# A change to a kernel

A Trainium2 kernel in raw Bass. Each change is traced through the code before it is run; then its result is given, and at the end why.

## The inputs

From the reference program:

~~~python
kernel_name = 'mk_vit_tower_postln_d2_tok_img768_r4_09508d'
~~~

The reference program's inputs, by name, type and shape:

~~~text
x: float32 [64, 3, 112, 112]
L0_tok_curve: int32 [256, 2]
L0_tok_proj_w: float32 [192, 3]
L0_tok_proj_b: float32 [192]
L0_attn_Win: float32 [768, 192]
L0_attn_conv_w: float32 [384, 1, 7]
L0_attn_conv_b: float32 [384]
L0_attn_Wx: float32 [448, 384]
L0_attn_A_log: float32 [384, 32]
L0_attn_D: float32 [384]
L0_attn_Wout: float32 [192, 384]
L0_attn_ln_g: float32 [192]
L0_attn_ln_b: float32 [192]
L0_ffn_weight: float32 [192, 192]
L1_attn_ln_g: float32 [192]
L1_attn_ln_b: float32 [192]
L1_attn_W_in: float32 [192, 384]
L1_attn_b_in: float32 [384]
L1_attn_W_conv: float32 [384, 1, 4]
L1_attn_b_conv: float32 [384]
L1_attn_W_xp: float32 [384, 208]
L1_attn_b_xp: float32 [208]
L1_attn_W_dt: float32 [384, 16]
L1_attn_b_dt: float32 [16]
L1_attn_W_us: float32 [16, 192]
L1_attn_b_us: float32 [192]
L1_attn_W_out: float32 [384, 192]
L1_attn_b_out: float32 [192]
L1_ffn_gate_weight: float32 [8, 192]
L1_ffn_gate_bias: float32 [8]
L1_ffn_w1: float32 [8, 128, 192]
L1_ffn_w2: float32 [8, 192, 128]
L1_ffn_w3: float32 [8, 128, 192]
L1_ffn_sw1: float32 [128, 192]
L1_ffn_sw2: float32 [192, 128]
L1_ffn_sw3: float32 [128, 192]
~~~

## The kernel

This version passes the check below. Parts that the changes do not touch are left out, as marked.

~~~python
import concourse.bass as bass
from concourse import mybir
from contextlib import ExitStack
import numpy as np
F32, BF16, I32 = mybir.dt.float32, mybir.dt.bfloat16, mybir.dt.int32
ALU, ACT, AX = mybir.AluOpType, mybir.ActivationFunctionType, mybir.AxisListType
IMAGES, CH, SIDE = 64, 3, 112
L, DM, DI, DS = 256, 192, 384, 32
TAPS0, TAPS1, N16 = 7, 4, 16
E, INTER = 8, 128
PAIR = 2
TOK = PAIR * L
UNITS = IMAGES // PAIR
TILES = TOK // 128
KC, KM = 96, DM // 96
CI = DI // 128
NG = 2
GROUPS = DS // NG
BLOCKS = GROUPS * CI
NA, NX = 2, 3
LAG = 2
ROUTE_OPS, SETUP_DVE, SETUP_ACT = 29, 16, 2
LOG_MAX = 88.0
PAD = TAPS0 - 1
EPS = 1e-5
BIG = 3.0e38
def columns(widths):
    at, start = {}, 0
    for name, w in widths:
        at[name] = (start, w)
        start += w
    return at, start
W128, N128 = columns([
    ("ident", 128), ("wx_bc", CI * 192), ("wx_d", CI * DI), ("wout", CI * DM), ("wo_x", 2 * DM),
    ("wxp", CI * DM), ("wsd", CI * 48), ("w2", (E + 1) * DM), ("a_log", CI * DS), ("cw0", CI * TAPS0),
    ("cb0", CI), ("dskip", CI), ("b_in", CI), ("cw1", CI * TAPS1), ("cb1", CI), ("part", 1), ("m1", 1),
    ("m2", 1), ("pw", CH * DM), ("pb", DM), ("gbias", E), ("ones", 128), ("b_out", DM), ("b_dt", 1),
    ("b_ds", 1), ("k", L), ("w_us", DM), ("lt4", 16), ("lt8", 64), ("half", TILES), ("eps", TILES)])
W96, N96 = columns([
    ("win", KM * 2 * DI), ("ffn", KM * DM), ("w_in", KM * DI), ("wo_y", KM * DM), ("gate", KM * E),
    ("w1", KM * (E + 1) * INTER), ("w3", KM * (E + 1) * INTER), ("g0", KM), ("b0", KM), ("g1", KM),
    ("b1", KM), ("by1", KM), ("by2", KM)])
POST = ["outproj", "res1", "norm1", "x1T", "ffn", "res2", "norm2", "prenorm", "xnT", "w_in", "conv1",
        "gate1", "xd", "dt", "decay", "states", "y1", "w_out", "res3", "norm3", "x3T", "gate", "route", "cwT"] + \
       [f"expert{e}" for e in range(E + 1)] + ["experts_end", "norm4"]
PRE = ["gather", "embed", "norm0", "x0T", "xz0", "xz1", "xz2", "xc_end", "bc", "bc_low", "delta0", "delta1", "delta2"]
def side_plan():
    plan = {b: [] for b in range(BLOCKS)}
    first, last = 3, BLOCKS - 4
    steps = [("post", s) for s in POST] + [("pre", s) for s in PRE]
    for n, s in enumerate(steps):
        plan[first + n * (last - first) // (len(steps) - 1)].append(s)
    return plan
PLAN = side_plan()
TAIL_BLOCK = 2
class Unit:
    def __init__(self, n, parity):
        self.n, self.parity = n, parity
        self.has_previous = not isinstance(n, int) or n > 0
    def nth(self, per_unit, k):
        return self.n * per_unit + k
    def before(self, per_unit, k):
        return self.n * per_unit + (k - per_unit)
def build(nc, x, curve, p128, p96, sel, sel_e, out, units=UNITS):
    ctx = ExitStack()
    with ctx:
        def sb(name, shape, dt=F32):
            return ctx.enter_context(nc.sbuf_tensor(name, shape, dt))
        def sem(name):
            return ctx.enter_context(nc.semaphore(name))
        w128, w96 = sb("w128", [128, N128]), sb("w96", [KC, N96])
        sel_sb, sel_e_sb = sb("sel_sb", [96, DS, 128], BF16), sb("sel_e_sb", [3 * E, E, 128], BF16)
        row_hot, col_hot = sb("row_hot", [SIDE, L]), sb("col_hot", [SIDE, L])
        diag_d = sb("diag_d", [128, CI, 128])
        def p(name, rows=128, **dims):
            a, w = W128[name]
            v = w128[0:rows, a:a + w]
            return v.rearrange("p (a b) -> p a b", **dims) if dims else v
        def q(name, **dims):
            a, w = W96[name]
            v = w96[:, a:a + w]
            return v.rearrange("p (a b) -> p a b", **dims) if dims else v
# ... lines 83 to 89 left out
        ktab, w_us, lt4, lt8, half, eps = p("k", N16), p("w_us", N16), p("lt4", a=4), p("lt8", a=8), p("half"), p("eps")
        win, ffn_w, w_in, wo_y = q("win", a=KM), q("ffn", a=KM), q("w_in", a=KM), q("wo_y", a=KM)
        gate_w, w1, w3 = q("gate", a=KM), q("w1", a=KM), q("w3", a=KM)
        g0, b0, g1, b1, by1, by2 = (q(n) for n in ("g0", "b0", "g1", "b1", "by1", "by2"))
        decay = sb("decay", [128, NA, NG, TOK])
        drive = sb("drive", [128, NX, NG, TOK])
        bc_rep = sb("bc_rep", [128, 2, 2, NG, TOK])
# ... lines 97 to 109 left out
        S = sb("S", [128, 7, TOK])
        gt_ = sb("gt_", [128, 308])
        cwT = sb("cwT", [3 * E, TOK], BF16)
# ... lines 113 to 125 left out
        y = [ctx.enter_context(nc.psum_tensor(f"y{c}", [128, TOK], F32)) for c in range(CI)]
        rep = ctx.enter_context(nc.psum_tensor("rep", [128, TOK], F32))
        T = [ctx.enter_context(nc.psum_tensor(f"T{c}", [128, TOK], F32)) for c in range(4)]
        def two(bank):
            return T[bank][:, 0:2 * DM].rearrange("p (a d) -> p a d", a=2)
        class Signal:
            def __init__(self, name, per_unit, step=1):
                self.sem, self.per_unit, self.step = sem(name), per_unit * step, step
            def of(self, unit, k=None):
                return self.sem, unit.nth(self.per_unit, self.per_unit if k is None else k * self.step)
            def before(self, unit):
                return self.sem, unit.nth(self.per_unit, 0)
        loaded, setup_act, setup_dve = sem("loaded"), sem("setup_act"), sem("setup_dve")
# ... lines 139 to 179 left out
        def run_units(eng, prologue, body, epilogue):
            prologue(Unit(0, 0))
            def one(n, parity):
                body(Unit(n, parity), Unit(n - 1, 1 - parity) if not isinstance(n, int) or n > 0 else None,
                     Unit(n + 1, 1 - parity) if not isinstance(n, int) or n < units - 1 else None)
            one(0, 0)
            one(1, 1)
            if units > 4:
                with eng.Fori(1, units // 2 - 1) as j:
                    one(j * 2, 0)
                    one(j * 2 + 1, 1)
            if units > 2:
                one(units - 2, 0)
                one(units - 1, 1)
            epilogue(Unit(units - 1, 1))
        def halves(ap):
            return ap.rearrange("p (b t) -> p b t", b=PAIR)
        def twice(ap):
            return ap.unsqueeze(1).broadcast_to([ap.shape[0], PAIR, L])
        def on_pool(b):
            return b % CI == 1
        def drives(b):
            pool = sum(on_pool(i) for i in range(b + 1))
            return b + 1 - pool, pool
        def rep_jobs(b):
            return [(i // NG, i % NG) for i in ((0, 1), (2,), (3,))[b % CI]]
        def rep_target(U, W, b):
            g = b // CI + 1
            return (U, g) if g < GROUPS else (W, 0)
        @block.sync
        def _(sp):
# ... lines 211 to 216 left out
            def load_images(W):
                if W.has_previous:
                    sp.wait_ge(*gather_pe.before(W))
                sp.dma_start(img[:, :, :], x[bass.ds(W.n * (PAIR * CH), PAIR * CH), :, :].rearrange(
                    "c h w -> h c w")).then_inc(img_in.sem, 16)
            def store(V):
                sp.wait_ge(*post_norm.of(V))
                sp.dma_start(out[bass.ds(V.n * TOK, TOK), :].rearrange("(k p) d -> p k d", p=128),
                             xs[:, :, :]).then_inc(out_done.sem, 16)
            def body(U, V, W):
                if W:
                    load_images(W)
                if V:
                    store(V)
            run_units(sp, load_images, body, store)
            sp.wait_ge(out_done.sem, 16 * units)
        @block.tensor
        def _(pe):
            mm = nc.tensor.matmul
            rep_reader = [None]
            def transposes(src, banks, done):
                for c in range(KM):
                    for k in range(TILES):
                        last = nc.tensor.transpose(T[banks[c]][0:KC, k * 128:(k + 1) * 128],
                                                   src[:, k, c * KC:(c + 1) * KC], ident)
                    last.then_inc(done.sem, 1)
            def token_major(dst, k, pairs, signal):
                for n, (lhs, rhs) in enumerate(pairs):
                    last = mm(dst[:, k % 2, :], lhs, rhs, start=(n == 0), stop=(n == len(pairs) - 1))
                if k % 2:
                    last.then_inc(signal.sem, 1)
            def tok(k):
                return slice(k * 128, (k + 1) * 128)
            def outproj(V):
                pe.wait_ge(*gated.of(V))
                for k in range(TILES):
                    token_major(two(k // 2), k, [(act1[:, c, tok(k)], wout[:, c, :]) for c in range(CI)], outproj_pe)
            def post_transpose(n, src, norm):
                def step(V):
                    pe.wait_ge(*post_norm.of(V, TILES * norm))
                    transposes(src, (2, 3), post_tp)
                return step
            def ffn(V):
                pe.wait_ge(*post_xT.of(V, KM))
                for k in range(TILES):
                    token_major(two(k // 2), k, [(xT[:, c, tok(k)], ffn_w[:, c, :]) for c in range(KM)], ffn_pe)
            def w_in_step(V):
                pe.wait_ge(*post_xT.of(V, 2 * KM))
                for m in range(CI):
                    for c in range(KM):
                        last = mm(T[m][:, :], w_in[:, c, m * 128:(m + 1) * 128], xT[:, c, :],
                                  start=(c == 0), stop=(c == KM - 1))
                    last.then_inc(w_in_pe.sem, 1)
            def xd(V):
                pe.wait_ge(*conv1_dve.of(V))
                for c in range(CI):
                    last = mm(T[3][0:48, :], wsd[:, c, :], act1[:, c, :], start=(c == 0), stop=(c == CI - 1))
                last.then_inc(xd_pe.sem, 1)
                for half_ in range(KM):
                    for c in range(CI):
                        mm(T[half_][0:KC, :], wxp[:, c, half_ * KC:(half_ + 1) * KC], act1[:, c, :],
                           start=(c == 0), stop=False, skip_group_check=True)
            def y1(V):
                pe.wait_ge(*states_dve.of(V))
                for half_ in range(KM):
                    mm(T[half_][0:KC, :], w_us[:, half_ * KC:(half_ + 1) * KC], s_v,
                       start=False, stop=True, skip_group_check=True).then_inc(y1_pe.sem, 1)
            def w_out(V):
                pe.wait_ge(*y1_act.of(V))
                for k in range(TILES):
                    token_major(two(2 + k // 2), k,
                                [(y1T[:, c, tok(k)], wo_y[:, c, :]) for c in range(KM)] +
                                [(act1[:, 1 + c, tok(k)], wo_x[:, c, :]) for c in range(2)] +
                                [(ones, b_out)], w_out_pe)
            def gate(V):
                pe.wait_ge(*post_xT.of(V))
                for k in range(TILES):
                    for c in range(KM):
                        last = mm(T[0][:, k * E:(k + 1) * E], xT[:, c, tok(k)], gate_w[:, c, :],
                                  start=(c == 0), stop=(c == KM - 1))
                last.then_inc(gate_pe.sem, 1)
            def cw_transpose(V):
                pe.wait_ge(*route_dve.of(V))
                for k in range(TILES):
                    last = nc.tensor.transpose(T[0][0:3 * E, tok(k)], cws[:, k, :], ident)
                last.then_inc(cwT_pe.sem, 1)
            def down(V, e):
                if e < E:
                    pe.wait_ge(*expert_scaled.of(V, e + 1))
                else:
                    pe.wait_ge(*expert_hid.of(V))
                for k in range(TILES):
                    last = mm(two(2 + k // 2)[:, k % 2, :], hid[:, e % 2, tok(k)], w2[:, e, :],
                              start=(e == 0 and k % 2 == 0), stop=(e == E), skip_group_check=True)
                last.then_inc(expert_down.sem, 1)
            def expert(e):
                def step(V, U, b):
                    if e == 0:
# ... lines 315 to 317 left out
                    for i, w in ((0, w1), (1, w3)):
                        if i and e:
                            pe.wait_ge(*expert_hid.of(V, 2 * e))
                        for c in range(KM):
                            last = mm(T[i][:, :], w[:, c, e * INTER:(e + 1) * INTER], xT[:, c, :],
                                      start=(c == 0), stop=(c == KM - 1))
                        last.then_inc(expert_up.sem, 1)
                    if e < E:
                        if rep_reader[0]:
                            pe.wait_ge(*rep_reader[0])
                        elif U:
                            pe.wait_ge(*rep_out.of(*rep_done(U, b)))
                        mm(rep[:, :], sel_e_sb[:, e, :], cwT[:, :], start=True, stop=True).then_inc(crep_mm.sem, 1)
                        rep_reader[0] = crep_out.of(V, e + 1)
                    if e:
                        down(V, e - 1)
                return step
            def experts_end(V):
                down(V, E)
            def gather(W, V):
                pe.wait_ge(*img_in.of(W))
                if W.has_previous:
                    pe.wait_ge(*delta_dve.before(W))
                if V:
                    pe.wait_ge(*res_dve.of(V))
                for ch in range(CH):
                    for b in range(PAIR):
                        last = mm(T[ch][0:SIDE, b * L:(b + 1) * L], img[:, b * CH + ch, :], row_hot[:, :],
                                  start=True, stop=True)
                    last.then_inc(gather_pe.sem, 1)
            def embed(W):
                pe.wait_ge(*gather_dve.of(W))
                for k in range(TILES):
                    token_major(two((3, 0)[k // 2]), k, [(masked[:, ch, tok(k)], pw[:, ch, :]) for ch in range(CH)],
                                embed_pe)
            def x0T(W):
                pe.wait_ge(*pre_norm.of(W))
                transposes(xn, (2, 3), pre_tp)
            def xz(m):
                def step(W):
# ... lines 358 to 362 left out
                    for i in range(2):
                        for c in range(KM):
                            last = mm(T[i][:, :], win[:, c, i * DI + m * 128:i * DI + (m + 1) * 128], xT[:, c, :],
                                      start=(c == 0), stop=(c == KM - 1))
                        last.then_inc(xz_pe.sem, 1)
                return step
            def bc(W):
                pe.wait_ge(*xz_dve.of(W))
                for i in range(2):
                    for c in range(CI):
                        last = mm(T[i][0:96, :], wx_bc[:, c, i * 96:(i + 1) * 96], xc[:, c, :],
                                  start=(c == 0), stop=(c == CI - 1))
                    last.then_inc(bc_pe.sem, 1)
            def delta_step(m):
                def step(W):
                    if m == 2:
                        pe.wait_ge(*bc_dve.of(W, 2))
                    bank = (2, 3, 0)[m]
                    for c in range(CI):
                        last = mm(T[bank][:, :], wx_d[:, c, m * 128:(m + 1) * 128], xc[:, c, :],
                                  start=(c == 0), stop=(c == CI - 1))
                    last.then_inc(delta_pe.sem, 1)
                return step
            post = {"outproj": outproj, "x1T": post_transpose(0, xs, 1), "ffn": ffn, "xnT": post_transpose(1, xn, 3),
                    "w_in": w_in_step, "xd": xd, "y1": y1, "w_out": w_out, "x3T": post_transpose(2, xs, 4),
                    "gate": gate, "cwT": cw_transpose, "experts_end": experts_end}
            experts = {f"expert{e}": expert(e) for e in range(E + 1)}
            pre = {"embed": embed, "x0T": x0T, "xz0": xz(0), "xz1": xz(1), "xz2": xz(2), "bc": bc,
                   "delta0": delta_step(0), "delta1": delta_step(1), "delta2": delta_step(2)}
            def replicate(unit, g, i, s):
                n = 4 * g + 2 * i + s
                if n == 0:
                    pe.wait_ge(*bc_dve.of(unit))
                if rep_reader[0]:
                    pe.wait_ge(*rep_reader[0])
                    rep_reader[0] = None
                elif n or unit.has_previous:
                    pe.wait_ge(*rep_out.of(unit, n))
                mm(rep[:, :], sel_sb[:, NG * g + s, :], bc_st[:, unit.parity, i, :], start=True,
                   stop=True).then_inc(rep_mm.sem, 1)
            def rep_done(U, b):
                return U, 4 * (b // CI + 1) + (2, 3, 4)[b % CI]
            def add_up(U, b):
                g, c = b // CI, b % CI
                if g == 0:
                    if U.has_previous:
                        pe.wait_ge(*gated.before(U))
                    mm(y[c][:, :], diag_d[:, c, :], xc[:, c, :], start=True, stop=False,
                       skip_group_check=True).then_inc(diag_in.sem, 1)
                pe.wait_ge(*weighted.of(U, b + 1))
                for s in range(NG):
                    last = mm(y[c][:, :], ident, drive[:, b % NX, s, :], start=False,
                              stop=(g == GROUPS - 1 and s == NG - 1), skip_group_check=True)
                last.then_inc(summed.sem, 1)
            def first_group(W):
                for i in range(2):
                    for s in range(NG):
                        replicate(W, 0, i, s)
            def prologue(W):
                pe.wait_ge(setup_dve, SETUP_DVE)
                pe.wait_ge(setup_act, SETUP_ACT)
                pe.wait_ge(loaded, 5 * 16)
                gather(W, None)
                for s in PRE:
                    if s in pre:
                        pre[s](W)
                first_group(W)
            def side(kind, s, U, V, W, b):
                if kind == "post" and V:
                    if s in experts:
                        experts[s](V, U, b)
                    elif s in post:
                        post[s](V)
                if kind == "pre" and W:
                    if s == "gather":
                        gather(W, V)
                    elif s in pre:
                        pre[s](W)
            def body(U, V, W):
                for b in range(BLOCKS):
                    unit, g = rep_target(U, W, b)
                    if unit:
                        for i, s in rep_jobs(b):
                            replicate(unit, g, i, s)
                    if b >= LAG:
                        add_up(U, b - LAG)
                    elif V:
                        add_up(V, BLOCKS + b - LAG)
                    for kind, s in PLAN[b]:
                        side(kind, s, U, V, W, b)
            def epilogue(V):
                for b in range(BLOCKS - LAG, BLOCKS):
                    add_up(V, b)
                rep_reader[0] = rep_out.of(V)
                for s in POST:
                    side("post", s, None, V, None, 0)
            run_units(pe, prologue, body, epilogue)
        @block.scalar
        def _(act):
            f = nc.scalar.activation
            def post_evacuate(n, scale=None, bias=None):
                def step(V):
                    for c in range(KM):
                        act.wait_ge(*post_tp.of(V, KM * n + c + 1))
                        if scale is None:
                            f(xT[:, c, :], T[2 + c][0:KC, :], ACT.Copy).then_inc(post_xT.sem, 1)
                        else:
                            f(xT[:, c, :], T[2 + c][0:KC, :], ACT.Identity, scale=scale[:, c:c + 1],
                              bias=bias[:, c:c + 1]).then_inc(post_xT.sem, 1)
                return step
            def w_in_step(V):
                for m in range(CI):
                    act.wait_ge(*w_in_pe.of(V, m + 1))
                    f(convin[:, m, :, PAD:], halves(T[m][:, :]), ACT.Identity,
                      bias=b_in[:, m:m + 1]).then_inc(w_in_act.sem, 1)
            def conv1(V):
                for m in range(CI):
                    act.wait_ge(*conv1_dve.of(V, CI * (TAPS1 - 1) + m + 1))
                    f(th[:, m, :], act1[:, m, :], ACT.Tanh).then_inc(conv1_act.sem, 1)
            def xd(V):
                act.wait_ge(*xd_pe.of(V))
                f(s_e, T[3][0:N16, :], ACT.Abs, bias=b_dt).then_inc(xd_act.sem, 1)
                f(s_x, T[3][0:N16, :], ACT.Identity, bias=b_dt).then_inc(xd_act.sem, 1)
                f(s_ds, T[3][32:48, :], ACT.Identity, bias=b_ds[32:48, :]).then_inc(xd_act.sem, 1)
                act.wait_ge(*xd_act.of(V, 1))
                f(s_e, s_e, ACT.Exp, scale=-1.0).then_inc(xd_act.sem, 1)
                act.wait_ge(*xd_act.of(V, 4))
                f(s_dt, s_e, ACT.Ln, bias=1.0).then_inc(xd_act.sem, 1)
            def decay_step(V):
                act.wait_ge(*dt_dve.of(V, 3))
                f(s_x, s_dt, ACT.Exp, scale=-1.0).then_inc(decay_act.sem, 1)
                f(halves(s_az)[:, :, 1:], halves(s_dt)[:, :, 1:], ACT.Exp, scale=-1.0).then_inc(decay_act.sem, 1)
                f(s_e, s_dt, ACT.Exp, scale=-0.5).then_inc(decay_act.sem, 1)
                act.wait_ge(*dt_dve.of(V))
                f(s_p, s_k, ACT.Exp, scale=-1.0).then_inc(decay_act.sem, 1)
                f(s_t, s_dt, ACT.Tanh, scale=0.5).then_inc(decay_act.sem, 1)
                f(s_k, s_k, ACT.Tanh, scale=0.5).then_inc(decay_act.sem, 1)
            def y1(V):
                for c in range(KM):
                    act.wait_ge(*y1_pe.of(V, c + 1))
                    f(y1T[:, c, :], T[c][0:KC, :], ACT.Identity, bias=by1[:, c:c + 1]).then_inc(y1_act.sem, 1)
            def gate(V):
                act.wait_ge(*gate_pe.of(V))
                f(r_score, T[0][:, 0:TILES * E], ACT.Tanh, scale=0.5).then_inc(gate_act.sem, 1)
            def cw_transpose(V):
                act.wait_ge(*cwT_pe.of(V))
                f(cwT[:, :], T[0][0:3 * E, :], ACT.Copy).then_inc(cwT_act.sem, 1)
            def expert(e):
                def step(V):
                    act.wait_ge(*expert_up.of(V, 2 * e + 1))
                    f(th[:, e % 3, :], T[0][:, :], ACT.Tanh).then_inc(expert_tanh.sem, 1)
                    if e < E:
                        act.wait_ge(*crep_mm.of(V, e + 1))
                        if e >= 2:
                            act.wait_ge(*expert_scaled.of(V, e - 1))
                        f(crep[:, e % 2, :], rep[:, :], ACT.Copy).then_inc(crep_out.sem, 1)
                return step
            def x0T(W):
                for c in range(KM):
                    act.wait_ge(*pre_tp.of(W, c + 1))
                    f(xT[:, c, :], T[2 + c][0:KC, :], ACT.Identity, scale=g0[:, c:c + 1],
                      bias=b0[:, c:c + 1]).then_inc(pre_xT.sem, 1)
            def tanh_xc(W, m):
                act.wait_ge(*xz_dve.of(W, 9 * m + TAPS0))
                f(th[:, 1, :], xc[:, m, :], ACT.Tanh).then_inc(xz_act.sem, 1)
            def xz(m):
                def step(W):
                    act.wait_ge(*xz_pe.of(W, 2 * m + 1))
                    f(convin[:, m, :, PAD:], halves(T[0][:, :]), ACT.Copy).then_inc(xz_act.sem, 1)
                    act.wait_ge(*xz_pe.of(W, 2 * m + 2))
                    f(th[:, 0, :], T[1][:, :], ACT.Tanh).then_inc(xz_act.sem, 1)
                    tanh_xc(W, m)
                return step
            def bc(W):
                for i in range(2):
                    act.wait_ge(*bc_pe.of(W, i + 1))
                    f(hi16[:, i, :], T[i][0:96, :], ACT.Copy).then_inc(bc_act.sem, 1)
            def bc_low(W):
                for i in range(2):
                    act.wait_ge(*bc_dve.of(W, i + 1))
                    f(hi16[:, i, :], low[:, i, :], ACT.Copy).then_inc(bc_act.sem, 1)
            def delta_step(m):
# ... lines 545 to 554 left out
                return step
            post = {"x1T": post_evacuate(0), "xnT": post_evacuate(1, g1, b1), "w_in": w_in_step, "conv1": conv1,
                    "xd": xd, "decay": decay_step, "y1": y1, "x3T": post_evacuate(2), "gate": gate,
                    "cwT": cw_transpose, **{f"expert{e}": expert(e) for e in range(E + 1)}}
            pre = {"x0T": x0T, "xz0": xz(0), "xz1": xz(1), "xz2": xz(2), "bc": bc, "bc_low": bc_low,
                   "delta0": delta_step(0), "delta1": delta_step(1), "delta2": delta_step(2)}
            def copy_rep(unit, g, i, s):
                n = 4 * g + 2 * i + s
                act.wait_ge(*rep_mm.of(unit, n + 1))
                if g >= 2 or unit.has_previous:
                    act.wait_ge(*weighted.of(unit, CI * (g - 1)))
                f(bc_rep[:, g % 2, i, s, :], rep[:, :], ACT.Copy).then_inc(rep_out.sem, 1)
            def decays(U, b):
                g, c = b // CI, b % CI
                if b == 0:
                    act.wait_ge(*delta_dve.of(U))
                if b >= NA or U.has_previous:
                    act.wait_ge(*scanned.of(U, b + 1 - NA))
                for s in range(NG):
                    n = NG * g + s
                    last = f(halves(decay[:, b % NA, s, :])[:, :, 1:], halves(delta[:, U.parity, c, :])[:, :, 1:],
                             ACT.Exp, scale=a_neg[:, c, n:n + 1])
                last.then_inc(decay_ready.sem, 1)
            def prologue(W):
                act.wait_ge(loaded, 5 * 16)
                al = w128[:, W128["a_log"][0]:W128["a_log"][0] + CI * DS]
                act.wait_ge(setup_dve, 3)
                f(al, al, ACT.Exp).then_inc(setup_act, 1)
                fw = w96[:, W96["ffn"][0]:W96["ffn"][0] + KM * DM]
                f(fw, fw, ACT.Sign).then_inc(setup_act, 1)
                act.wait_ge(setup_dve, SETUP_DVE)
                for s in PRE:
                    if s in pre:
                        pre[s](W)
                for i in range(2):
                    for s in range(NG):
                        copy_rep(W, 0, i, s)
            def body(U, V, W):
                for b in range(BLOCKS):
                    decays(U, b)
                    unit, g = rep_target(U, W, b)
                    if unit:
                        for i, s in rep_jobs(b):
                            copy_rep(unit, g, i, s)
                    for kind, s in PLAN[b]:
                        if kind == "post" and V and s in post:
                            post[s](V)
                        if kind == "pre" and W and s in pre:
                            pre[s](W)
            def epilogue(V):
                for s in POST:
                    if s in post:
                        post[s](V)
            run_units(act, prologue, body, epilogue)
        @block.vector
        def _(dve):
            v = nc.vector
            def norm_stats(unit, src, stat, before):
                for k in range(TILES):
                    v.bn_stats(stats[:, k, :], src[:, k, :]).then_inc(stat.sem, 1)
                dve.wait_ge(*stat.of(unit, before + TILES))
                v.memset(spare[:, :], 0.0)
                for k in range(TILES):
                    v.bn_aggr(mv[:, k, :], stats[:, k, :]).then_inc(stat.sem, 1)
            def norm_apply(unit, dst, src, rst, norm, n):
                dve.wait_ge(*rst.of(unit, 2 * n + 2))
                for k in range(TILES):
                    v.tensor_scalar(dst[:, k, :], src[:, k, :], mv[:, k, 0:1], rstd[:, k:k + 1], ALU.subtract,
                                    ALU.mult).then_inc(norm.sem, 1)
            def res1(V):
                if V.has_previous:
                    dve.wait_ge(*out_done.before(V))
                for b in range(2):
                    dve.wait_ge(*outproj_pe.of(V, b + 1))
                    v.scalar_tensor_tensor(xs[:, 2 * b:2 * b + 2, :], h0[:, V.parity, 2 * b:2 * b + 2, :], 2.0,
                                           two(b), ALU.mult, ALU.add).then_inc(res_dve.sem, 1)
                dve.wait_ge(*res_dve.of(V, 2))
                norm_stats(V, xs, post_stats, 0)
            def residual(n, pe_signal, bank, stat):
                def step(V):
                    for b in range(2):
                        dve.wait_ge(*pe_signal.of(V, b + 1 if pe_signal is not expert_down else None))
                        v.tensor_tensor(xs[:, 2 * b:2 * b + 2, :], xs[:, 2 * b:2 * b + 2, :], two(bank + b),
                                        ALU.add).then_inc(res_dve.sem, 1)
                    dve.wait_ge(*res_dve.of(V, 2 * n))
                    norm_stats(V, xs, post_stats, 8 * stat)
                return step
            def norm(n, dst):
                def step(V):
                    norm_apply(V, dst, xs, post_rstd, post_norm, n)
                    if n == 1:
                        dve.wait_ge(*post_norm.of(V, 2 * TILES))
                        norm_stats(V, xs, post_stats, 16)
                return step
            def conv1(V):
                for t in range(TAPS1):
                    for m in range(CI):
# ... lines 652 to 657 left out
                        else:
                            dve.wait_ge(*conv1_dve.of(V, CI * (t - 1) + m + 1))
                            v.scalar_tensor_tensor(halves(act1[:, m, :]), src, w, halves(act1[:, m, :]), ALU.mult,
                                                   ALU.add).then_inc(conv1_dve.sem, 1)
            def gate1(V):
                for m in range(CI):
                    dve.wait_ge(*conv1_act.of(V, m + 1))
                    v.scalar_tensor_tensor(act1[:, m, :], th[:, m, :], 1.0, act1[:, m, :], ALU.add,
                                           ALU.mult).then_inc(conv1_dve.sem, 1)
            def dt_step(V):
                dve.wait_ge(*xd_act.of(V))
                v.memset(halves(s_az)[:, :, 0:1], 0.0).then_inc(dt_dve.sem, 1)
                v.scalar_tensor_tensor(s_dt, s_e, 0.69, s_dt, ALU.mult, ALU.max).then_inc(dt_dve.sem, 1)
                dve.wait_ge(*dt_dve.of(V, 2))
                v.scalar_tensor_tensor(s_dt, s_x, 0.0, s_dt, ALU.max, ALU.add).then_inc(dt_dve.sem, 1)
                dve.wait_ge(*dt_dve.of(V, 3))
                v.tensor_tensor(halves(s_k), halves(s_dt), twice(ktab), ALU.mult).then_inc(dt_dve.sem, 1)
            def states_step(V):
                n = [0]
                def then(ins):
                    n[0] += 1
                    ins.then_inc(states_dve.sem, 1)
                    dve.wait_ge(*states_dve.of(V, n[0]))
# ... lines 681 to 691 left out
            def route(V):
                n = [0]
                def then(ins):
                    n[0] += 1
                    ins.then_inc(route_dve.sem, 1)
                    dve.wait_ge(*route_dve.of(V, n[0]))
                def wide(ap, a, b, axis):
                    return ap.unsqueeze(axis).broadcast_to([128, TILES, a, b])
                G = E // 2
# ... lines 701 to 728 left out
            def then_rank(v, then, val, n, lower, dst, wide):
# ... lines 730 to 737 left out
                then(v.tensor_scalar(dst, dst, 2.0, None, ALU.is_lt))
            def expert(e):
                def step(V):
                    dve.wait_ge(*expert_tanh.of(V, e + 1))
# ... lines 742 to 749 left out
                return step
            def gather(W):
                for ch in range(CH):
                    dve.wait_ge(*gather_pe.of(W, ch + 1))
                    v.tensor_tensor(halves(masked[:, ch, :]), halves(T[ch][0:SIDE, :]), twice(col_hot[:, :]),
                                    ALU.mult).then_inc(gather_dve.sem, 1)
            def embed(W):
                for b in range(2):
                    dve.wait_ge(*embed_pe.of(W, b + 1))
                    v.tensor_tensor(h0[:, W.parity, 2 * b:2 * b + 2, :], two((3, 0)[b]),
                                    pb.unsqueeze(1).broadcast_to([128, 2, DM]), ALU.add).then_inc(embed_dve.sem, 1)
                dve.wait_ge(*embed_dve.of(W))
                norm_stats(W, h0[:, W.parity], pre_stats, 0)
            def norm0(W):
                norm_apply(W, xn, h0[:, W.parity], pre_rstd, pre_norm, 0)
            def xc_gate(W, m):
                dve.wait_ge(*xz_act.of(W, 3 * m + 3))
                v.scalar_tensor_tensor(xc[:, m, :], th[:, 1, :], 1.0, xc[:, m, :], ALU.add,
                                       ALU.mult).then_inc(xz_dve.sem, 1)
            def xz(m):
# ... lines 770 to 789 left out
                return step
            def xc_end(W):
                xc_gate(W, CI - 1)
            def bc(W):
                for i in range(2):
                    dve.wait_ge(*bc_act.of(W, i + 1))
                    v.scalar_tensor_tensor(low[:, i, :], hi16[:, i, :], m1, T[i][0:96, :], ALU.mult,
                                           ALU.add).then_inc(bc_dve.sem, 1)
            def bc_low(W):
                for i in range(2):
                    dve.wait_ge(*bc_act.of(W, i + 3))
                    v.scalar_tensor_tensor(bc_st[:, W.parity, i, :], hi16[:, i, :], m2, low[:, i, :], ALU.mult,
                                           ALU.add).then_inc(bc_dve.sem, 1)
            def delta_step(m):
                def step(W):
                    bank, r = (2, 3, 0)[m], m % 2
                    dve.wait_ge(*delta_act.of(W, 3 * m + 3))
                    v.scalar_tensor_tensor(soft[:, r, 1, :], soft[:, r, 0, :], 0.69, soft[:, r, 1, :], ALU.mult,
                                           ALU.max).then_inc(delta_dve.sem, 1)
                    dve.wait_ge(*delta_dve.of(W, 2 * m + 1))
                    v.scalar_tensor_tensor(delta[:, W.parity, m, :], T[bank][:, :], 0.0, soft[:, r, 1, :], ALU.max,
                                           ALU.add).then_inc(delta_dve.sem, 1)
                return step
# ... lines 813 to 817 left out
            pre = {"gather": gather, "embed": embed, "norm0": norm0, "xz0": xz(0), "xz1": xz(1), "xz2": xz(2),
                   "xc_end": xc_end, "bc": bc, "bc_low": bc_low,
                   "delta0": delta_step(0), "delta1": delta_step(1), "delta2": delta_step(2)}
            def scan(U, b):
                g, c = b // CI, b % CI
# ... lines 823 to 835 left out
                flat = drive[:, b % NX].rearrange("p s t -> p (s t)")
                v.tensor_tensor_scan(flat, decay[:, b % NA].rearrange("p s t -> p (s t)"), flat, 0.0, ALU.mult,
                                     ALU.add).then_inc(scanned.sem, 1)
            def tail(V):
                for c in range(CI):
                    dve.wait_ge(*summed.of(V, BLOCKS - CI + c + 1))
                    v.tensor_tensor(act1[:, c, :], y[c][:, :], gz[:, V.parity, c, :],
                                    ALU.mult).then_inc(gated.sem, 1)
            def prologue(W):
                n = [0]
                def setup(ins):
                    n[0] += 1
                    ins.then_inc(setup_dve, 1)
                setup(v.memset(decay[:, :, :, :], 0.0))
                setup(v.memset(convin[:, :, :, :], 0.0))
                dve.wait_ge(loaded, 5 * 16)
                al = w128[:, W128["a_log"][0]:W128["a_log"][0] + CI * DS]
                setup(v.tensor_scalar(al, al, LOG_MAX, None, ALU.min))
                setup(v.tensor_scalar(row_hot[:, :], curve_i[:, 1, :], part, None, ALU.is_equal))
                setup(v.tensor_scalar(col_hot[:, :], curve_i[:, 0, :], part, None, ALU.is_equal))
                for name, w in (("cw0", CI * TAPS0), ("cb0", CI), ("cw1", CI * TAPS1), ("cb1", CI)):
                    ap = w128[:, W128[name][0]:W128[name][0] + w]
                    setup(v.tensor_scalar(ap, ap, 0.5, None, ALU.mult))
                setup(v.tensor_scalar(win[:, :, DI:], win[:, :, DI:], 0.5, None, ALU.mult))
                setup(v.tensor_scalar(w1, w1, 0.5, None, ALU.mult))
                setup(v.tensor_tensor(by1, by1, by2, ALU.add))
                for c in range(CI):
                    setup(v.tensor_scalar(diag_d[:, c, :], ident, dskip[:, c:c + 1], None, ALU.mult))
                dve.wait_ge(setup_act, 1)
                setup(v.tensor_scalar(al, al, -1.0, None, ALU.mult))
                assert n[0] == SETUP_DVE
                dve.wait_ge(setup_dve, SETUP_DVE)
                for s in PRE:
                    if s in pre:
                        pre[s](W)
            def body(U, V, W):
                for b in range(BLOCKS):
                    scan(U, b)
                    if b == TAIL_BLOCK and V:
                        tail(V)
                    for kind, s in PLAN[b]:
                        if kind == "post" and V and s in post:
                            post[s](V)
                        if kind == "pre" and W and s in pre:
                            pre[s](W)
            def epilogue(V):
                tail(V)
                for s in POST:
                    if s in post:
                        post[s](V)
            run_units(dve, prologue, body, epilogue)
        @block.gpsimd
        def _(pool):
            g_ = nc.gpsimd
            def rstd_step(n, stat, rst):
                def step(unit):
                    pool.wait_ge(*stat.of(unit, 8 * (n + 1)))
                    g_.tensor_tensor(rstd[:, :], mv[:, :, 1], eps, ALU.add).then_inc(rst.sem, 1)
                    pool.wait_ge(*rst.of(unit, 2 * n + 1))
                    g_.tensor_tensor(rstd[:, :], rstd[:, :], half, ALU.pow).then_inc(rst.sem, 1)
                return step
            def expert(e):
                def step(V):
                    pool.wait_ge(*expert_hid.of(V, 2 * e + 2))
                    pool.wait_ge(*crep_out.of(V, e + 1))
                    g_.tensor_tensor(hid[:, e % 2, :], hid[:, e % 2, :], crep[:, e % 2, :],
                                     ALU.mult).then_inc(expert_scaled.sem, 1)
                return step
            def delta_step(m):
                def step(W):
                    pool.wait_ge(*delta_dve.of(W, 2 * m + 2))
                    g_.tensor_tensor(du[:, W.parity, m, :], delta[:, W.parity, m, :], xc[:, m, :],
                                     ALU.mult).then_inc(delta_pool.sem, 1)
                return step
            post = {"res1": rstd_step(0, post_stats, post_rstd), "res2": rstd_step(1, post_stats, post_rstd),
                    "norm2": rstd_step(2, post_stats, post_rstd), "res3": rstd_step(3, post_stats, post_rstd),
                    "experts_end": rstd_step(4, post_stats, post_rstd), **{f"expert{e}": expert(e) for e in range(E)}}
            pre = {"embed": rstd_step(0, pre_stats, pre_rstd), "delta0": delta_step(0), "delta1": delta_step(1),
                   "delta2": delta_step(2)}
            def drive_block(U, b):
                g, c = b // CI, b % CI
                pool.wait_ge(*rep_out.of(U, 4 * g + 2))
                if b < CI:
                    pool.wait_ge(*delta_pool.of(U))
                if b >= NX or U.has_previous:
                    pool.wait_ge(*summed.of(U, b + 1 - NX))
                g_.tensor_tensor(drive[:, b % NX], du[:, U.parity, c, :].unsqueeze(1).broadcast_to([128, NG, TOK]),
                                 bc_rep[:, g % 2, 0], ALU.mult).then_inc(drive_pool.sem, 1)
            def weigh(U, b):
                pool.wait_ge(*scanned.of(U, b + 1))
                pool.wait_ge(*rep_out.of(U, 4 * (b // CI) + 4))
                g_.tensor_tensor(drive[:, b % NX], drive[:, b % NX], bc_rep[:, (b // CI) % 2, 1],
                                 ALU.mult).then_inc(weighted.sem, 1)
            def prologue(W):
                pool.wait_ge(setup_dve, SETUP_DVE)
                for s in PRE:
                    if s in pre:
                        pre[s](W)
            def body(U, V, W):
                for b in range(BLOCKS):
                    if b + 1 < BLOCKS and on_pool(b + 1):
                        drive_block(U, b + 1)
                    weigh(U, b)
                    for kind, s in PLAN[b]:
                        if kind == "post" and V and s in post:
                            post[s](V)
                        if kind == "pre" and W and s in pre:
                            pre[s](W)
            def epilogue(V):
                for s in POST:
                    if s in post:
                        post[s](V)
            run_units(pool, prologue, body, epilogue)
def pack(parts, layout, width, rows):
    packed = np.zeros((rows, width), np.float32)
    for name, a in parts.items():
        start, w = layout[name]
        a = a.reshape(a.shape[0], -1)
        assert a.shape[1] == w, (name, a.shape, w)
        packed[:a.shape[0], start:start + w] = a
    return packed
def chunks(w, rows):
    return w.reshape(w.shape[0] // rows, rows, -1).transpose(1, 0, 2)
def per_channel(a, rows):
    return a.reshape(a.shape[0] // rows, rows, -1).transpose(1, 0, 2)
def layout(i):
    wx = i["L0_attn_Wx"].T
    bc = np.concatenate([wx[:, 0:DS]] * 3 + [wx[:, DS:2 * DS]] * 3, axis=1)
    wo = i["L1_attn_W_out"]
    wo_x = np.zeros((256, DM), np.float32)
    wo_x[64:128] = wo[DM:256]
    wo_x[128:256] = wo[256:384]
    wsd = np.zeros((DI, 48), np.float32)
    wsd[:, 0:N16] = i["L1_attn_W_dt"]
    wsd[:, 32:48] = i["L1_attn_W_xp"][:, DM:]
    up = lambda w, s: np.concatenate([w, s[None]], 0).transpose(2, 0, 1).reshape(DM, -1)
    w2 = np.concatenate([i["L1_ffn_w2"], i["L1_ffn_sw2"][None]], 0).transpose(2, 0, 1)
    third = np.arange(96) // DS
    b_ds = np.zeros((48, 1), np.float32)
    b_ds[32:48, 0] = i["L1_attn_b_xp"][DM:]
    earlier = lambda n: np.tril(np.ones((n, n), np.float32), -1)
    rows = lambda a, n: np.broadcast_to(np.asarray(a, np.float32).reshape(1, -1), (n, np.asarray(a).size))
    p128 = pack({
        "ident": np.eye(128), "wx_bc": chunks(bc, 128), "wx_d": chunks(wx[:, 2 * DS:], 128),
        "wout": chunks(i["L0_attn_Wout"].T, 128), "wo_x": chunks(wo_x, 128),
        "wxp": chunks(i["L1_attn_W_xp"][:, 0:DM], 128), "wsd": chunks(wsd, 128), "w2": w2,
        "a_log": per_channel(i["L0_attn_A_log"], 128), "cw0": per_channel(i["L0_attn_conv_w"][:, 0], 128),
        "cb0": per_channel(i["L0_attn_conv_b"], 128), "dskip": per_channel(i["L0_attn_D"], 128),
        "b_in": per_channel(i["L1_attn_b_in"], 128), "cw1": per_channel(i["L1_attn_W_conv"][:, 0], 128),
        "cb1": per_channel(i["L1_attn_b_conv"], 128), "part": np.arange(128)[:, None],
        "m1": np.where(third >= 1, -1, 0)[:, None], "m2": np.where(third >= 2, -1, 0)[:, None],
        "pw": rows(i["L0_tok_proj_w"].T, SIDE), "pb": rows(i["L0_tok_proj_b"], 128),
        "gbias": rows(i["L1_ffn_gate_bias"], 128), "ones": np.ones((1, 128)), "b_out": i["L1_attn_b_out"][None],
        "b_dt": i["L1_attn_b_dt"][:, None], "b_ds": b_ds, "k": rows(np.arange(L - 1, -1, -1), N16),
        "w_us": i["L1_attn_W_us"], "lt4": rows(earlier(4), 128), "lt8": rows(earlier(8), 128),
        "half": np.full((128, TILES), -0.5), "eps": np.full((128, TILES), EPS)}, W128, N128, 128)
    p96 = pack({
        "win": chunks(i["L0_attn_Win"].T, KC), "ffn": chunks(i["L0_ffn_weight"].T, KC),
        "w_in": chunks(i["L1_attn_W_in"], KC), "wo_y": chunks(wo[0:DM], KC),
        "gate": chunks(i["L1_ffn_gate_weight"].T, KC), "w1": chunks(up(i["L1_ffn_w1"], i["L1_ffn_sw1"]), KC),
        "w3": chunks(up(i["L1_ffn_w3"], i["L1_ffn_sw3"]), KC), "g0": per_channel(i["L0_attn_ln_g"], KC),
        "b0": per_channel(i["L0_attn_ln_b"], KC), "g1": per_channel(i["L1_attn_ln_g"], KC),
        "b1": per_channel(i["L1_attn_ln_b"], KC), "by1": per_channel(i["L1_attn_b_xp"][0:DM], KC),
        "by2": per_channel(i["L1_attn_b_us"], KC)}, W96, N96, KC)
    bf = _mybir_np(BF16)
    one_of = lambda n: np.repeat(np.tile(np.eye(n, dtype=np.float32), (3, 1)), 128, axis=1).astype(bf)
    return {"x": i["x"].reshape(IMAGES * CH, SIDE, SIDE), "curve": np.ascontiguousarray(i["L0_tok_curve"].T),
            "p128": p128, "p96": p96, "sel": one_of(DS), "sel_e": one_of(E)}
def _mybir_np(dt):
    return mybir.dt.np(dt)
def program(arrays, units=UNITS):
    import concourse.bacc as bacc
    nc = bacc.Bacc("TRN2", target_bir_lowering=False, num_devices=1)
    aps = [nc.dram_tensor(f"in_{n}", a.shape, mybir.dt.from_np(a.dtype), kind="ExternalInput").ap()
           for n, a in arrays.items()]
    out = nc.dram_tensor("result", (IMAGES * L, DM), F32, kind="ExternalOutput").ap()
    build(nc, *aps, out, units=units)
    return nc
def kernel(**inputs):
    from concourse.bass_utils import run_bass_kernel_spmd
    arrays = layout({k: np.asarray(a) for k, a in inputs.items()})
    nc = program(arrays)
    got = run_bass_kernel_spmd(nc, [{f"in_{n}": a for n, a in arrays.items()}], core_ids=[0])
    return got.results[0]["result"].reshape(IMAGES, L, DM)
~~~

## The check

Each version is built for the chip and then run in the instruction-level simulator with its race detector on. The run must end, and the outputs must be finite and agree with the reference within bounds. A version can fail by a data race, a semaphore race, a deadlock, NaN or inf, wrong values, a read of memory that it has not written, or a refusal by the build. The simulator fills memory that was never written with NaN and refuses most reads of bytes that still belong to an earlier tile.

## Change 1, to the kernel above

~~~diff
--- before.py
+++ after.py
@@ -444,12 +444,12 @@
                     if unit:
                         for i, s in rep_jobs(b):
                             replicate(unit, g, i, s)
+                    for kind, s in PLAN[b]:
+                        side(kind, s, U, V, W, b)
                     if b >= LAG:
                         add_up(U, b - LAG)
                     elif V:
                         add_up(V, BLOCKS + b - LAG)
-                    for kind, s in PLAN[b]:
-                        side(kind, s, U, V, W, b)
             def epilogue(V):
                 for b in range(BLOCKS - LAG, BLOCKS):
                     add_up(V, b)
@@ -1003,17 +1003,16 @@
             "p128": p128, "p96": p96, "sel": one_of(DS), "sel_e": one_of(E)}
 def _mybir_np(dt):
     return mybir.dt.np(dt)
-def program(arrays, units=UNITS):
-    import concourse.bacc as bacc
-    nc = bacc.Bacc("TRN2", target_bir_lowering=False, num_devices=1)
+def declare(nc, arrays, units=UNITS):
     aps = [nc.dram_tensor(f"in_{n}", a.shape, mybir.dt.from_np(a.dtype), kind="ExternalInput").ap()
            for n, a in arrays.items()]
     out = nc.dram_tensor("result", (IMAGES * L, DM), F32, kind="ExternalOutput").ap()
     build(nc, *aps, out, units=units)
-    return nc
 def kernel(**inputs):
+    import concourse.bacc as bacc
     from concourse.bass_utils import run_bass_kernel_spmd
     arrays = layout({k: np.asarray(a) for k, a in inputs.items()})
-    nc = program(arrays)
+    nc = bacc.Bacc("TRN2", target_bir_lowering=False, num_devices=1)
+    declare(nc, arrays)
     got = run_bass_kernel_spmd(nc, [{f"in_{n}": a for n, a in arrays.items()}], core_ids=[0])
     return got.results[0]["result"].reshape(IMAGES, L, DM)
~~~

### Trace

1. Hunk by hunk.
   - Hunk 1, tensor `body`: the `for kind, s in PLAN[b]` loop moves ahead of `add_up(U, b - LAG)` (or `add_up(V, ...)`). This moves the `summed` and `diag_in` increments and the writes of `y[c]` later than the side waits and the T-bank writes. No count changes.
   - Hunk 2, host: `program` becomes `declare`, and `kernel` creates `nc` itself.

2. Host part. `declare(nc, arrays)` makes the same `in_...` tensors in dict order, then calls `build(nc, *aps, out, units=units)`. `kernel` builds the same Bacc object. The result name is unchanged, so this part closes.

3. First trips. For b=0 and b=1 `PLAN[b]` is empty, since `first` is 3. `add_up(V, 46)` and `add_up(V, 47)` are still issued before block 2. The vector `tail(V)` at block 2 waits for `summed.of(V, 46..48)` and then increments `gated`. Block 3's `outproj` waits for `gated.of(V)`, which needs nothing that moved behind it. Block 2 has no side step, so `add_up(U, 0)` is unchanged there.

4. Memory. Does the swap put two writers on one bank? `add_up` writes only `y[c]`, and the side steps write `T` and `rep`. `add_up` reads `xc` at g=0 in blocks 2 to 4, while pre steps that rewrite `xc` come near the end. `rep_reader` is touched only by `replicate` and `expert`, whose relative order is kept. No access pair changes.

5. Who waits on the moved increment? Pool: `drive_block(U, b + 1)` opens pool block b when `(b + 1) % 3 == 1`, so when b is a multiple of 3. For block number b+1 it waits `summed.of(U, (b + 1) + 1 - 3)`, i.e. b-1 increments, the last being `add_up(b - 2)`, which the tensor queue issues in its own block b. Previously that stood before the side steps; now it stands after them. Question: does any tensor side step of a block b with b % 3 == 0 wait on something pool produces in block b after `drive_block`?

6. The plan by hand. POST has 24 + 9 + 2 = 35 entries and PRE 13, so 48 steps. `first` is 3, `last` 44, and a step lands at 3 + n*41//47. Two steps share a block for n = (0,1) at block 3, (7,8) at 9, (15,16) at 16, (23,24) at 23, (31,32) at 30 and (39,40) at 37. Counting POST gives expert0 = 24, so expert7 = 31 and expert8 = 32: 31*41 = 1271, //47 = 27, and 32*41 = 1312, //47 = 27. Both sit in block 30.

7. Block 9 holds `prenorm` and `xnT`. Tensor `xnT` waits for `post_norm.of(V, 12)`, made by vector `prenorm` in block 9. Its rstd comes from pool `norm2` (n=6, 6*41//47 = 5, block 8), before pool's `drive_block(10)`. Vector's `scan(U, 9)` comes first and its drive lines are left out, so this place is not decided here.

8. Block 30 with V present (unit 1 is the first). Tensor issues expert7, then expert8. In expert8, `if e: down(V, e - 1)` calls `down(V, 7)`, and since 7 < E it executes `pe.wait_ge(*expert_scaled.of(V, 8))`. The eighth `expert_scaled` increment of V is made by pool `expert(7)`, one per expert, in pool's `PLAN[30]`.
   - Pool block 30 starts with `on_pool(31)`: 31 % 3 = 1, true. So `drive_block(U, 31)` runs first and waits `summed.of(U, 29)`.
   - The 29th `summed` increment of U is `add_up(U, 28)`. Tensor block 29 issued `add_up(U, 27)`, giving 28.
   - `add_up(U, 28)` is issued in tensor block 30, now after the side loop, hence behind the wait on `expert_scaled`.
   
   So tensor waits for pool's `expert(7)`, pool waits for tensor's `add_up(28)`. Each wait stands in its engine's own program ahead of the instruction the other needs. Could another engine supply either? `summed` is incremented in the printed lines only by `last.then_inc(summed.sem, 1)` in `add_up`, and `expert_scaled` only by pool's `expert`. Neither can be met early.

9. In the earlier order, `add_up(U, 28)` needed only `weighted.of(U, 29)`, from pool's `weigh(28)` in block 28, so it came free before expert8. That explains why the passing code has no cycle here.

10. Other pairs briefly. Blocks 16, 23 and 37 are not multiples of 3, so pool's block there opens with `weigh`, not a `summed` wait. The left-out lines of `states_step` and `xz` do not affect the finding at block 30.

11. Weighing. The memory accesses stay ordered and the host rewrite is neutral. The cycle at block 30 of unit 1 depends on no timing: tensor stops at `expert_scaled` count 8 and pool at `summed` count 29, with the other engines soon following. If block 9 closes a cycle too, the class is the same. The forecast is a hang, met before any output of unit 0 is complete.

Verdict before the run: it deadlocks (chance of passing: 3 in 100).

### Result

The version deadlocked.

~~~text
DeadlockException: Deadlock detected!
simulate(): machine quiescent with 43 timeline(s) still parked — deadlock:
  core 0 I-13017: parked on SemWait { wait: SyncWait { sync_type: semaphore, id: 112, ant_name: Some("summed"), wait_mode: sem_ge_imm, wait_value: Some(77), wait_reg: None }, receive_overhead_ns: 35 }
  core 0 I-4977: parked on SemWait { wait: SyncWait { sync_type: semaphore, id: 105, ant_name: Some("rep_mm"), wait_mode: sem_ge_imm, wait_value: Some(111), wait_reg: None }, receive_overhead_ns: 4 }
  core 0 I-63: parked on SemWait { wait: SyncWait { sync_type: semaphore, id: 117, ant_name: Some("post_norm"), wait_mode: sem_ge_imm, wait_value: Some(20), wait_reg: None }, receive_overhead_ns: 0 }
  core 0 I-8694: parked on SemWait { wait: SyncWait { sync_type: semaphore, id: 109, ant_name: Some("drive_pool"), wait_mode: sem_ge_imm, wait_value: Some(27), wait_reg: None }, receive_overhead_ns: 11 }
  core 0 I-931: parked on SemWait { wait: SyncWait { sync_type: semaphore, id: 150, ant_name: Some("expert_scaled"), wait_mode: sem_ge_imm, wait_value: Some(8), wait_reg: None }, receive_overhead_ns: 29 }
[cut]
~~~

## Trying a fix

Step 8 found this. `summed` 77 is 48 + 29, pool's wait in `drive_block(U, 31)` of unit 1; `expert_scaled` 8 is tensor's wait in expert8. The repair must issue `add_up(28)` between expert7 and expert8: block 30 needs its second side step behind `add_up`, its first may stay ahead.

~~~diff
--- before.py
+++ after.py
@@ -445,5 +445,5 @@
                         for i, s in rep_jobs(b):
                             replicate(unit, g, i, s)
-                    for kind, s in PLAN[b]:
+                    for kind, s in PLAN[b][:1]:
                         side(kind, s, U, V, W, b)
                     if b >= LAG:
@@ -451,4 +451,6 @@
                     elif V:
                         add_up(V, BLOCKS + b - LAG)
+                    for kind, s in PLAN[b][1:]:
+                        side(kind, s, U, V, W, b)
             def epilogue(V):
                 for b in range(BLOCKS - LAG, BLOCKS):
~~~

In block 30, expert7 needs `expert_scaled` 7 from pool block 29, which does not wait for tensor block 30. Then `add_up(28)` frees `drive_block(31)`, pool reaches `expert(7)`, and expert8 proceeds. Side steps keep their mutual order and all counts stay. Later single-step blocks take their inputs from earlier blocks; unit 0 already ran its pre steps in the changed order. A left-out wait or an ordering carried indirectly by a side signal remains a small risk. Chance of passing: 94 in 100.

The patched version passed the check.

The run confirms that the hang is gone; the patched version was not run on a chip. The patch cures the fault. It gives up part of the change: in blocks 3, 9, 16, 23, 30 and 37 the second step again follows `add_up`, though the trace finds a cycle in block 30 alone. In block 3 this changes nothing on tensor, since `res1` has no tensor step. The text before the run says that `add_up(28)` must stand between expert7 and expert8; it is enough that it stands ahead of expert8, and in the kernel before the change it stands ahead of both. Another place to mend is `side_plan`, by giving expert7 and expert8 separate blocks; no run tested that.

## Why change 1 failed

The rule is in the code: a wait cannot be met by an increment queued behind it on an engine that is itself held up by that wait. The kernel before the change had the same waits and the same plan, but its `add_up` stood ahead of the side steps. The Trainium skill's page on debugging hangs lists unsatisfiable semaphore waits as a cause, so a chip would hang too (not run).

The trace in hindsight. The forecast was right, and step 8 decided it.

Step 4 has one false statement: "`rep_reader` is touched only by `replicate` and `expert`". The epilogue also sets it, with `rep_reader[0] = rep_out.of(V)`; this does not affect the finding.

Step 7 left block 9 undecided because of the left-out `scan` lines. The result settles it: unit 1 passed block 9 and reached block 30. The recount of the plan in step 6 holds.

To carry over. When side work is moved ahead of a signalling instruction on one engine's queue, list every wait in that side work. For each one, find the engine that makes the awaited increment and check whether that engine, directly or through other engines, must first get the signal now queued behind the wait. Blocks that hold two dependent side steps, as block 30 does, are a good place to begin.
